# A change to a kernel

A Trainium2 kernel in raw Bass. Each change is traced through the code before it is run; then its result is given, and at the end why.

## The inputs

From the reference program:

~~~python
kernel_name = 'mk_early_fusion_embed_d1_tok_img768_r4_24fd2d'
~~~

The reference program's inputs, by name, type and shape:

~~~text
x: float32 [64, 3, 84, 84]
x_txt: int32 [64, 32]
L0_tok_w0: float32 [12, 3, 3, 3]
L0_tok_s0: float32 [12]
L0_tok_b0: float32 [12]
L0_tok_wdw: float32 [588, 1, 3, 3]
L0_tok_sdw: float32 [588]
L0_tok_bdw: float32 [588]
L0_tok_wpw: float32 [588, 12, 1, 1]
L0_tok_spw: float32 [588]
L0_tok_bpw: float32 [588]
L0_tok_w1: float32 [48, 12, 4, 4]
L0_tok_s1: float32 [48]
L0_tok_b1: float32 [48]
L0_tok_w2: float32 [48, 48, 2, 2]
L0_tok_s2: float32 [48]
L0_tok_b2: float32 [48]
L0_tok_w3: float32 [192, 48, 2, 2]
L0_tok_s3: float32 [192]
L0_tok_b3: float32 [192]
L0_txt_embedding: float32 [50257, 192]
L0_txt_pos_encoding: float32 [1, 512, 192]
L0_txt_ln_g: float32 [4, 192]
L0_txt_ln_b: float32 [4, 192]
L0_txt_in_w: float32 [4, 576, 192]
L0_txt_conv_w: float32 [4, 288, 1, 3]
L0_txt_dt_w: float32 [4, 288, 288]
L0_txt_dt_b: float32 [4, 288]
L0_txt_out_w: float32 [4, 192, 288]
L0_txt_layer_scale: float32 [4, 192]
L0_txt_final_g: float32 [192]
L0_txt_final_b: float32 [192]
L0_attn_W_qkv: float32 [192, 4608]
L0_attn_b_qkv: float32 [4608]
L0_attn_W_proj: float32 [1536, 192]
L0_attn_b_proj: float32 [192]
L0_ffn_Wr: float32 [8, 192]
L0_ffn_Wi: float32 [8, 768, 192]
L0_ffn_bi: float32 [8, 768]
L0_ffn_Wo: float32 [8, 192, 768]
L0_ffn_bo: float32 [8, 192]
~~~

## The kernel

This version passes the check below. Parts that the changes do not touch are left out, as marked.

~~~python
from contextlib import ExitStack
import concourse.bass as bass
from concourse import mybir
F32 = mybir.dt.float32
F32R = mybir.dt.float32r
BF16 = mybir.dt.bfloat16
I32 = mybir.dt.int32
U32 = mybir.dt.uint32
ALU = mybir.AluOpType
ACT = mybir.ActivationFunctionType
AX_X = mybir.AxisListType.X
BATCH = 64
D = 192
HALF = D // 2
TEXT_LEN = 32
IMG_LEN = 25
SEQ = IMG_LEN + TEXT_LEN
TOKENS = BATCH * SEQ
EPS = 1e-5
LN2 = 0.6931471805599453
LAYERS = 4
# ... lines 22 to 25 left out
def text_stage(nc, io, wait_carrier):
# ... lines 27 to 33 left out
    IN, C = 2 * DI_CHUNKS, DI_CHUNKS
    with ExitStack() as ctx:
        def sb(name, shape, dt=F32):
            return ctx.enter_context(nc.sbuf_tensor("txt_sb_" + name, shape, dt))
        def ps(name, shape):
            return ctx.enter_context(nc.psum_tensor("txt_ps_" + name, shape, F32))
        def sem(name):
            return ctx.enter_context(nc.semaphore("txt_" + name))
# ... lines 42 to 48 left out
        taps = sb("taps", [HALF, LAYERS, C, 3])
# ... lines 50 to 74 left out
        const_loaded = sem("const_loaded")
# ... lines 76 to 103 left out
        scaled = sem("scaled")
        final_ready = sem("final_ready")
        h_stored = sem("h_stored")
# ... lines 107 to 402 left out
HEADS = 8
TILES = TOKENS // PAIR
SCALING = float(D) ** 0.5
def attention_stage(nc, io, rows, wait_carrier):
    GB = 4
    GT = GB * SEQ
# ... lines 409 to 411 left out
    BLOCKS = 2 * HEADS // 2 * 3
# ... lines 413 to 415 left out
    STAGES = 3
    PART = 4
# ... lines 418 to 421 left out
    BIG, SMALL = 128, D - 128
    PIECES_AT = ((0,), (1, 2), (3,), (4, 5))
    with ExitStack() as ctx:
        def sb(name, shape, dt=F32):
            return ctx.enter_context(nc.sbuf_tensor("att_sb_" + name, shape, dt))
        def ps(name, shape):
            return ctx.enter_context(nc.psum_tensor("att_ps_" + name, shape, F32))
        def sem(name):
            return ctx.enter_context(nc.semaphore("att_" + name))
# ... lines 431 to 469 left out
        const_loaded = sem("const_loaded")
# ... lines 471 to 645 left out
        def _(pe):
# ... lines 647 to 671 left out
            def project_values(group, piece):
# ... lines 673 to 679 left out
                mm.then_inc(v_done, 1)
            def scores(b, par, j):
# ... lines 682 to 688 left out
                mm.then_inc(scored, 1)
            def turn_probs(b, j):
# ... lines 691 to 696 left out
                last.then_inc(probs_turned, 1)
            def mix_values(b, j):
# ... lines 699 to 706 left out
                mm.then_inc(out_done, 1)
            def project_out(pair, pair_par):
# ... lines 709 to 715 left out
                mm.then_inc(proj_done, 1)
# ... lines 717 to 746 left out
            pe.wait_ge(const_loaded, 16 * 4)
# ... lines 748 to 762 left out
        def _(act):
# ... lines 764 to 767 left out
            def take_blocks(group, par, blocks):
                for blk in blocks:
# ... lines 770 to 777 left out
                    if third < 2:
                        act.activation(wide[:, 2 * cp + third, :], slot, ACT.Identity,
                                       bias=qk_b[:, blk:blk + 1]).then_inc(ring_read, 1)
                    else:
                        act.activation(narrow[:, 2 * cp, :], slot[0:SMALL, :], ACT.Identity,
                                       bias=qk_b[0:SMALL, blk:blk + 1])
                        act.activation(narrow[:, 2 * cp + 1, :], slot[SMALL:128, :], ACT.Identity,
                                       bias=qk_b[SMALL:128, blk:blk + 1]).then_inc(ring_read, 1)
            def take_mixed(b, pair, j):
# ... lines 787 to 793 left out
                for odd in range(2):
                    last = act.activation(outT_rest[odd * SMALL:(odd + 1) * SMALL, pair_par, :, tokens],
                                          mixed[0:SMALL, 1, odd:HEADS:2, :], ACT.Copy)
                last.then_inc(outT_ready, 1)
# ... lines 798 to 813 left out
            act.wait_ge(const_loaded, 16 * 4)
# ... lines 815 to 823 left out
        def _(dve):
# ... lines 825 to 854 left out
            def add_residual(pair, par, t):
                dve.wait_ge(proj_done, pair + 1)
                dve.tensor_tensor(h1[:, par, t, :], h1[:, par, t, :], proj_ps[:, 0:D], ALU.add).then_inc(h1_ready, 1)
# ... lines 858 to 866 left out
            def out_normalise(tile, par, t):
                dve.wait_ge(out_rstd_ready, tile + 1)
                dve.sem_inc(wait_carrier, 1)
                dve.tensor_scalar(rows[:, bass.ds(tile, 1), 0:D].rearrange("p t d -> p (t d)"), h1[:, par, t, :],
                                  out_mv[:, 0:1], out_rstd[:, 0:1], ALU.subtract, ALU.mult).then_inc(out_normed, 1)
# ... lines 872 to 886 left out
            def body(group, par, k):
                for j in range(GB):
# ... lines 889 to 914 left out
                    dve.tensor_reduce(row_sum[:], p, AX_X, ALU.add).then_inc(sum_step, 1)
                    dve.wait_ge(sum_step, b * 3 + 1)
                    dve.tensor_scalar(sum_scaled[:], row_sum[:], SCALING, None, ALU.mult).then_inc(sum_step, 1)
# ... lines 918 to 920 left out
                    dve.tensor_tensor(p, p, wide(inv_sum), ALU.mult).then_inc(probs_ready, 1)
# ... lines 922 to 929 left out
            dve.wait_ge(const_loaded, 16 * 4)
# ... lines 931 to 942 left out
            take_turned_probs(BATCH - 1)
            dve.wait_ge(h_biased, groups)
            add_residual(TILES - 1, 1, 1)
            out_statistics(TILES - 1, 1, 1)
            out_normalise(TILES - 1, 1, 1)
IMG = 84
GRID = 7
REG = IMG // GRID
C0, C1, C2 = 3, 12, 48
SETS = 10
PER_SET = 5
UNITS = 4
UI = 8
IN_ROWS = PER_SET * C0 * 3
# ... lines 957 to 962 stand in the diff
    Y0 = 2 + (REG + 2) * ROW_Y0
    RPX = REG * REG
    PIX = UI * RPX
    TAPS, SPOTS = 16, 9
    OUT = IMG // 4
    KEPT = OUT - 1
    BI = 2 * UI
# ... lines 970 to 999 stand in the diff
        def ps(name, shape):
            return ctx.enter_context(nc.psum_tensor("img_ps_" + name, shape, F32))
        def sem(name):
            return ctx.enter_context(nc.semaphore("img_" + name))
        eye = sb("eye", [128, 64])
        w0 = sb("w0", [128, 3, 64])
# ... lines 1006 to 1017 stand in the diff
        diag = sb("diag", [128, 2, 9, 64])
        acc = sb("acc", [128, ACCS, PIX])
        y1 = sb("y1", [128, 2, PIX])
        y1_pe = sb("y1_pe", [128, 2, PIX // 2])
# ... lines 1022 to 1040 stand in the diff
        dw_tap = sem("dw_tap")
        dw_done = sem("dw_done")
        y1_ready = sem("y1_ready")
        pw_done = sem("pw_done")
# ... lines 1045 to 1056 stand in the diff
            return slice(64 * h, 64 * h + 64)
        def shifted(tile, ky, kx):
            at = ky * ROW_Y0 + kx
            return tile[:, at:at + REG * ROW_Y0].rearrange("p (y g c) -> p y g c", g=UI, c=PITCH)
        def images(lanes, s, i, first, ky, kx):
            return shifted(y0[lanes, s % 2, i], ky, kx)[:, :, first:first + 2, 0:REG]
        def window(s, i, ky, kx):
            return shifted(y0[:, s % 2, i], ky, kx).rearrange("p y g c -> p (y g) c")[:, :, 0:REG]
        def by_tap(lanes, j, bank):
            return y2[lanes, 2 * j + bank].rearrange("p (d n) -> p d n", d=4)[:, :, 0:2 * REG * 3].rearrange(
# ... lines 1067 to 1074 stand in the diff
            def load_x(n):
                if n >= UNITS * SETS:
                    return
                s, i = divmod(n, UNITS)
                if n >= 2:
                    before = divmod(n - 2, UNITS)
                    sp.wait_ge(ring_filled, ring_at["conv0", before[0], before[1], 1] + 1)
# ... lines 1082 to 1088 stand in the diff
                sp.wait_ge(taps_stored[b], 32 * (s + 1))
                if s >= 1:
                    sp.wait_ge(ring_filled, ring_at["conv1", s - 1, b] + 1)
                src = io["img_taps"][b].rearrange("h (r k c) (t n) -> k c t (h r) n", k=2, c=C1 // 2, t=TAPS)
                for k in range(2):
                    sp.dma_start(cols[:, b, k], src[k].rearrange("c t r n -> (c t) r n")).then_inc(cols_loaded[b], 16)
# ... lines 1095 to 1111 stand in the diff
                at = UNITS * (s + 1) + 2
                load_x(at)
                load_x(at + 1)
                if s >= 1:
                    store_taps(s - 1, 0)
                load_x(at + 2)
                if s >= 1:
                    load_cols(s - 1, 0)
                if s < SETS:
                    swap(s)
                if s >= 1:
                    store_taps(s - 1, 1)
# ... lines 1124 to 1145 stand in the diff
                k = ring_at[use]
                if k >= 2:
                    pe.wait_ge(ring_emptied, k - 1)
                return ring[:, k % 2]
            def conv0(s, i):
                n = UNITS * s + i
                pe.wait_ge(x_loaded[n % 2], 32 * (n // 2 + 1))
                for j in range(2):
                    out = enter("conv0", s, i, j)
                    for dx in range(3):
                        for h, c in QUADS:
                            at = (4 * j + 2 * c) * XI
                            rows = x[64 * h:64 * h + IN_ROWS, n % 2, at:at + 2 * XI].rearrange("p (r c) -> p r c", c=REG + 2)
                            mm = pe.matmul(out[full_half(c), h, 0:2 * RPX], w0[64 * h:64 * h + IN_ROWS, dx, :],
                                           rows[:, :, dx:dx + REG], start=(dx == 0), stop=(dx == 2))
# ... lines 1161 to 1167 stand in the diff
                    for c, h in QUADS:
                        mm = pe.matmul(out[full_half(h), c, 0:2 * RPX], diag[half(c), s % 2, t, :],
# ... lines 1170 to 1180 stand in the diff
                else:
# ... lines 1182 to 1188 stand in the diff
                        else:
                            src = y1[half(c), (PE_UNIT * s + i) % 2].rearrange("p (y g c) -> p y g c", g=UI, c=REG)[:, :, at:at + 2]
                        pe.matmul(by_tap(full_half(h), j, c), w, split_x(src), start=True, stop=False)
                    for c, h in QUADS:
                        if i == PE_UNIT and c != h:
                            src = shifted(y0_swapped[half(c)], 1, 1)[:, :, 4 * j + 2 * c:4 * j + 2 * c + 2, 0:REG]
                        elif i == PE_UNIT:
                            src = images(half(c), s, i, 4 * j + 2 * c, 1, 1)
                        else:
                            src = images(half(c), s, i, 4 * j + 2 * h, 1, 1)
                        mm = pe.matmul(by_tap(full_half(h), j, c), eye[half(c), :], split_x(src), start=False, stop=True)
                mm.then_inc(pw_done, 1)
            def conv1(s, b):
                pe.wait_ge(cols_loaded[b], 32 * (s + 1))
                out = enter("conv1", s, b)
                for bank in range(2):
                    for k in range(2):
                        for side in range(2):
                            spots = cols[:, b, k, side * PER_SET:(side + 1) * PER_SET, bank * UI * SPOTS:(bank + 1) * UI * SPOTS]
# ... lines 1208 to 1255 stand in the diff
                for j in range(2):
# ... lines 1257 to 1263 stand in the diff
            def gelu_depthwise(s, i):
                m = PE_UNIT * s + i
# ... lines 1266 to 1285 stand in the diff
                    src = y2[:].rearrange("p b (d n) -> p b d n", d=4)[:, :, :, 0:2 * REG * 3].rearrange(
                        "p b d (g v w e) -> p w b d g v e", v=3, w=4, e=3)[:, dy]
                    last = act.activation(dst, src, ACT.Gelu, bias=par[:, s, P_BPW:P_BPW + 1])
                last.then_inc(taps_ready, 1)
            def take_conv1(s, b):
                k = ring_at["conv1", s, b]
                act.wait_ge(ring_filled, k + 1)
                for bank in range(2):
                    src = ring[:, k % 2, bank, 0:PER_SET * UI * SPOTS].rearrange("p (f y x) -> p f y x", y=3, x=3 * PER_SET)
                    at = b * BI + bank * UI
                    for ry in range(GRID):
                        r0, r1 = max(PER_SET * s, GRID * ry), min(PER_SET * (s + 1), GRID * (ry + 1))
                        if r0 >= r1:
                            continue
                        ny, x0 = min(3, KEPT - 3 * ry), 3 * (r0 - GRID * ry)
                        nx, from_x = min(3 * (r1 - r0), KEPT - x0), 3 * (r0 - PER_SET * s)
                        dst = z1[:, at:at + UI].rearrange("p f (y x) -> p f y x", x=KEPT)[:, :, 3 * ry:3 * ry + ny, x0:x0 + nx]
# ... lines 1303 to 1346 stand in the diff
                        m = PE_UNIT * s + i
                        out = acc[:, m % ACCS, :].rearrange("p (n c) -> p n c", c=REG)
                        w = par[:, s, P_DW + 3 * ky + kx:P_DW + 3 * ky + kx + 1]
                        src = window(s, i, ky, kx)
                        if k == 0:
                            dve.wait_ge(ring_emptied, ring_at["conv0", s, i, 1] + 1)
                            if m >= ACCS:
                                dve.wait_ge(y1_ready, m - ACCS + 1)
                            done = dve.tensor_scalar(out, src, w, None, ALU.mult)
                        else:
# ... lines 1357 to 1370 stand in the diff
ROW = D + 2
SLOT = 128
SLOTS = (2 * TOKENS + EXPERTS * (SLOT - 1)) // SLOT
REGION = TOKENS + SLOT
SPARE = EXPERTS * REGION
def routing_stage(nc, io, best, slots):
    BT = ROUTE_TILES
    NB = TILES // BT
    BE = BT * EXPERTS
    with ExitStack() as ctx:
        def sb(name, shape, dt=F32):
            return ctx.enter_context(nc.sbuf_tensor("rt_sb_" + name, shape, dt))
        def ps(name, shape):
            return ctx.enter_context(nc.psum_tensor("rt_ps_" + name, shape, F32))
        def sem(name):
            return ctx.enter_context(nc.semaphore("rt_" + name))
# ... lines 1387 to 1394 left out
        zeros = sb("zeros", [128, D])
        pad_rows = sb("pad_rows", [128, ROW])
        second = sb("second", [PAIR, TILES, ROW])
        rows = (best, second)
# ... lines 1399 to 1408 left out
        before = sb("before", [PAIR, TILES + 1, EXPERTS])
# ... lines 1410 to 1431 left out
        const_loaded = sem("const_loaded")
# ... lines 1433 to 1456 left out
        def _(sp):
            for dst, name in ((ident, "ident"), (router_w, "router_w"), (earlier, "earlier"), (token_no, "token_no"),
                              (pad_no, "pad_no"), (region_at, "region_at"), (slot_no, "slot_no")):
                sp.dma_start(dst[:], io[name]).then_inc(const_loaded, 16)
            sp.wait_ge(consts_set, 3)
            sp.dma_start(io["out"][TOKENS:TOKENS + SLOT], zeros[:]).then_inc(zeros_stored, 16)
# ... lines 1463 to 1465 left out
            for e in range(EXPERTS):
                at = sp.value_load(pad_at[0:1, e:e + 1], min_val=e * REGION, max_val=e * REGION + TOKENS)
                sp.dma_start(io["dispatch"][bass.ds(at, SLOT), :], pad_rows[:]).then_inc(pads_stored, 16)
# ... lines 1469 to 1471 left out
        def _(pool):
            pool.iota(number[:], pattern=[[1, EXPERTS]], base=0, channel_multiplier=0,
                      allow_small_or_imprecise_dtypes=True).then_inc(consts_set, 1)
            pool.memset(zeros[:], 0.0).then_inc(consts_set, 1)
            pool.memset(pad_rows[:], 0.0).then_inc(consts_set, 1)
            pool.wait_ge(consts_set, 3)
            def dispatch(b):
# ... lines 1479 to 1482 left out
                for t in range(b * BT, (b + 1) * BT):
                    for k in range(2):
                        pool.indirect_dma_start(io["dispatch"], bass.IndirectOffsetOnAxis(dest[:, k, t:t + 1], 0),
                                                rows[k][:, t, :], None).then_inc(scattered, 16)
# ... lines 1487 to 1490 left out
        def _(pe):
            pe.wait_ge(const_loaded, 16 * 7)
            def turn(t):
                if t >= 2:
                    pe.wait_ge(xnT_ready, t - 1)
                for h in range(2):
                    last = pe.transpose(turned_ps[:, t % 2, h * PAIR:(h + 1) * PAIR],
                                        best[:, t, h * HALF:(h + 1) * HALF], ident[0:PAIR, 0:PAIR])
                last.then_inc(turned, 1)
            def logits_of(t):
# ... lines 1501 to 1504 left out
                for h in range(2):
                    mm = pe.matmul(logits_ps[:, b % 2, i * EXPERTS:(i + 1) * EXPERTS], xnT[:, t % 2, h, :],
                                   router_w[:, h, :], start=(h == 0), stop=(h == 1))
                mm.then_inc(logits_done, 1)
            def count(b):
                at = slice(b * BT, (b + 1) * BT)
# ... lines 1511 to 1529 left out
        def _(act):
            def ratio_of(b):
                at = slice(b * BT, (b + 1) * BT)
                act.wait_ge(gap_ready, b + 1)
                act.activation(ratio[:, at], gap[:, at], ACT.Exp).then_inc(ratio_ready, 1)
# ... lines 1535 to 1544 left out
        def _(dve):
# ... lines 1546 to 1551 left out
            def route(b):
# ... lines 1553 to 1561 left out
                dve.tensor_tensor(gap[:, at], top[:, at, 1], top[:, at, 0], ALU.subtract).then_inc(gap_ready, 1)
# ... lines 1563 to 1570 left out
                dve.tensor_tensor(either[:, at], picked[:, 0], picked[:, 1], ALU.add).then_inc(either_ready, 1)
# ... lines 1572 to 1582 left out
                dve.tensor_tensor(place[:], place_ps[:, b % 2, 0:BE].rearrange("p (t e) -> p t e", e=EXPERTS),
                                  region_at[:], ALU.add).then_inc(place_read, 1)
# ... lines 1585 to 1591 left out
                dve.tensor_copy(dest[:, :, at], dest_f[:]).then_inc(dest_ready, 1)
            dve.memset(before[:, 0, :], 0.0).then_inc(before_ready, 1)
            dve.wait_ge(before_ready, 1)
            dve.wait_ge(consts_set, 3)
            dve.wait_ge(const_loaded, 16 * 7)
# ... lines 1597 to 1628 left out
def expert_stage(nc, io, slots, wait_carrier):
# ... lines 1630 to 1633 left out
    HB = FB // 2
    with ExitStack() as ctx:
        def sb(name, shape, dt=F32):
            return ctx.enter_context(nc.sbuf_tensor("moe_sb_" + name, shape, dt))
        def ps(name, shape):
            return ctx.enter_context(nc.psum_tensor("moe_ps_" + name, shape, F32))
        def sem(name):
            return ctx.enter_context(nc.semaphore("moe_" + name))
# ... lines 1642 to 1724 left out
        def _(pool):
            def add(s, i, k):
# ... lines 1727 to 1731 left out
                pool.indirect_dma_start(io["out"], bass.IndirectOffsetOnAxis(x[:, i, D:D + 1].bitcast(U32), 0),
                                        result[:, i % 2, :], None, compute_op=ALU.add).then_inc(added, 16)
# ... lines 1734 to 1736 left out
        def _(pe):
            def turn(s, i, k):
# ... lines 1739 to 1741 left out
                for h in range(2):
                    last = pe.transpose(turned_ps[:, i % 2, h * SLOT:(h + 1) * SLOT],
                                        x[:, i, h * HALF:(h + 1) * HALF], ident[:])
                last.then_inc(turned, 1)
            def up(s, i, k):
                pe.wait_ge(up_loaded[i % 2], use_of_pair(i, k) * 32)
                pe.wait_ge(xT_ready, s + 1)
                for b in range(2):
                    if reached(s, 2):
                        pe.wait_ge(hidden_ready, (s - 2) * FB + (b + 1) * HB)
                    for m in range(b * HB, (b + 1) * HB):
                        for h in range(2):
                            mm = pe.matmul(up_ps[:, (i % 2) * 2 + b, (m - b * HB) * SLOT:(m - b * HB + 1) * SLOT],
                                           up_w[:, i % 2, h, m * 128:(m + 1) * 128], xT[:, i % 2, h, :],
                                           start=(h == 0), stop=(h == 1))
                    mm.then_inc(up_done, 1)
            def down_of(s, i, k):
# ... lines 1759 to 1762 left out
                for m in range(FB):
                    mm = pe.matmul(down_ps[:, i % 2, 0:D], hidden[:, i % 2, m, :],
                                   down[:, i % 2, m * D:(m + 1) * D], start=(m == 0), stop=(m == FB - 1))
                mm.then_inc(down_done, 1)
# ... lines 1767 to 1787 left out
        def _(act):
            def gelu(s, i, k):
# ... lines 1790 to 1792 left out
                for m in range(FB):
                    if m % HB == 0:
                        act.wait_ge(up_done, s * 2 + (m // HB + 1))
                    act.activation(hidden[:, i % 2, m, :],
                                   up_ps[:, (i % 2) * 2 + m // HB, (m % HB) * SLOT:(m % HB + 1) * SLOT], ACT.Gelu,
                                   bias=up_b[:, i % 2, m:m + 1]).then_inc(hidden_ready, 1)
            over_slots(act, gelu)
        @block.vector
        def _(dve):
# ... lines 1802 to 1807 left out
            def weigh(s, i, k):
# ... lines 1809 to 1812 left out
                dve.tensor_tensor(biased[:, i % 2], down_ps[:, i % 2, 0:D], down[:, i % 2, FB * D:(FB + 1) * D],
                                  ALU.add).then_inc(bias_added, 1)
# ... lines 1815 to 1838 left out
def build_program(nc, io):
    with nc.semaphore("wait_carrier") as wait_carrier:
        image_stage(nc, io, wait_carrier)
        text_stage(nc, io, wait_carrier)
        with nc.sbuf_tensor("slots", [1, 3, SLOTS], I32) as slots:
            with nc.sbuf_tensor("rows", [PAIR, TILES, ROW], F32) as rows:
                attention_stage(nc, io, rows, wait_carrier)
                routing_stage(nc, io, rows, slots)
            expert_stage(nc, io, slots, wait_carrier)
def _layouts(a):
# ... lines 1849 to 1876 left out
    pw = a["L0_attn_W_proj"].reshape(HEADS, D, D)
# ... lines 1878 to 1886 left out
        for dy in range(3):
# ... lines 1888 to 1890 left out
    for i in range(UNITS):
        for h in range(2):
            for e in range(UI):
                j, c, odd = e // 4, e % 4 // 2, e % 2
                image = 32 * c + UI * i + 4 * j + 2 * h + odd if i == PE_UNIT else 32 * h + UI * i + e
                img_x[:, i, h, :, e] = patches[:, :, image]
    out["img_x"] = img_x.reshape(SETS * UNITS, 2, IN_ROWS, UI * XI)
    w0 = np.zeros((2, 64, 3, 64), f)
    for r in range(PER_SET):
        w0[:, r * 9:(r + 1) * 9, :, r * C1:(r + 1) * C1] = a["L0_tok_w0"].transpose(1, 2, 3, 0).reshape(9, 3, C1)
    out["img_w0"] = w0.reshape(128, 3, 64)
    def on_lanes(v):
        return np.tile(np.pad(v, ((0, 64 - LANES), (0, 0))), (2, 1))
    out["img_sb0"] = on_lanes(np.tile(np.stack([a["L0_tok_s0"], a["L0_tok_b0"]], 1), (PER_SET, 1)))
    def by_region(v):
        return np.pad(v.reshape(GRID * GRID, C1, -1), ((0, 1), (0, 0), (0, 0))).reshape(SETS, LANES, -1)
    par = np.concatenate([by_region(a["L0_tok_wdw"]), by_region(a["L0_tok_sdw"]), by_region(a["L0_tok_bdw"]), by_region(a["L0_tok_bpw"])], 2)
    out["img_par"] = on_lanes(par.transpose(1, 0, 2).reshape(LANES, -1)).reshape(128, SETS, -1)
    wpw = by_region(a["L0_tok_wpw"]).reshape(SETS, PER_SET, C1, C1)
    spw = by_region(a["L0_tok_spw"]).reshape(SETS, PER_SET, C1)
    pw = np.zeros((2, 2, 64, SETS, 64), f)
    for r in range(PER_SET):
# ... lines 1913 to 1933 stand in the diff
    down_b = np.broadcast_to(a["L0_ffn_bo"][:, None, :], (EXPERTS, P, D))
    out["up_b"] = a["L0_ffn_bi"].reshape(EXPERTS, F // P, P).transpose(0, 2, 1)
    out["down_w"] = np.concatenate([down_w, down_b], 2)
    out["earlier"] = np.stack([np.triu(np.ones((PAIR, PAIR)), 1), np.ones((PAIR, PAIR))], 1).astype(np.float32)
    out["token_no"] = np.arange(TOKENS, dtype=np.int32).reshape(TILES, PAIR).T
    out["pad_no"] = (TOKENS + np.arange(SLOT, dtype=np.int32))[:, None]
    starts = np.arange(EXPERTS, dtype=np.float32) * REGION
    out["region_at"] = np.broadcast_to(starts, (PAIR, ROUTE_TILES, EXPERTS))
    out["slot_no"] = np.arange(SLOTS, dtype=np.float32)[None]
    return {name: np.ascontiguousarray(v) for name, v in out.items()}
def kernel(**inputs):
# ... lines 1945 to 1949 left out
    io = {name: nc.dram_tensor("in_" + name, v.shape, mybir.dt.from_np(v.dtype), kind="ExternalInput").ap()
          for name, v in arrays.items()}
    io["out"] = nc.dram_tensor("out_dram", (TOKENS + SLOT, D), F32, kind="ExternalOutput").ap()
    io["h"] = nc.dram_tensor("h_dram", (TOKENS, D), F32).ap()
    io["v"] = nc.dram_tensor("v_dram", (TOKENS, HEADS * D), F32).ap()
    io["img_taps"] = nc.dram_tensor("img_taps_dram", (2, 2, LANES, 16 * 2 * UI * 9), F32).ap()
    io["dispatch"] = nc.dram_tensor("dispatch_dram", (SPARE + SLOT, ROW), F32).ap()
# ... lines 1957 to 1959 left out
~~~

## The check

Each version is built for the chip and then run in the instruction-level simulator with its race detector on. The run must end, and the outputs must be finite and agree with the reference within bounds. A version can fail by a data race, a semaphore race, a deadlock, NaN or inf, wrong values, a read of memory that it has not written, or a refusal by the build. The simulator fills memory that was never written with NaN and refuses most reads of bytes that still belong to an earlier tile. The race detector takes semaphore waits and drains, with what follows from them, as order. Queue order serves between TensorE's matmuls and transposes, except in the row-tile case below; on another engine it does not order a compute instruction's write after an earlier compute instruction's read, whatever the distance. It also counts as data races, when nothing orders them, two engines on one PSUM bank and 32-partition quadrant, reads included; two matmuls from different row tiles of one tiling mode into one bank and quadrant; and two Pool instructions in which different Q7 cores both read or both write the same 16 partitions, the cores being counted from each operand's start partition. A wait on an engine's compute instruction covers its earlier compute instructions. Most reads of SBUF or PSUM bytes last written under another tensor's name are refused, padding included.

## Change 1, to the kernel above

~~~diff
--- before.py
+++ after.py
@@ -957,6 +957,7 @@
 LANES = PER_SET * C1
 XI = REG * (REG + 2)
 PE_UNIT = UNITS - 1
+ONES_ROW = (1.0, 16.0)
 def image_stage(nc, io, wait_carrier):
     PITCH = REG + 1
     ROW_Y0 = UI * PITCH
@@ -970,30 +971,47 @@
     RUN = BI * SPOTS
     P_DW, P_SDW, P_BDW, P_BPW, P_LEN = 0, 9, 10, 11, 12
     ORDER = [(1, 1)] + [(i // 3, i % 3) for i in range(9) if i != 4]
-    ACCS = 4
+    ACCS = 5
+    OUT_X = 5
     QUADS = [(0, 0), (0, 1), (1, 0), (1, 1)]
-    ring_at = {}
+    LAST = SETS - 1
+    LATE = 3
+    STRIP = OUT_X * BATCH // 4
+    CONV2_AFTER = {4: 0, 6: 1, 7: 2}
+    ring_at, pw_at = {}, {}
     def enter_ring(*use):
         ring_at[use] = len(ring_at)
+    def enter_pw(s, i):
+        pw_at[s, i] = len(pw_at)
     for i in range(UNITS):
         for j in range(2):
             enter_ring("conv0", 0, i, j)
-    for s in range(SETS + 1):
+    for s in range(SETS):
         if s >= 1:
             enter_ring("dw", s - 1, 0)
         if s >= 2:
-            enter_ring("conv1", s - 2, 1)
+            enter_ring("conv1", s - 2, 0)
+        if s - 1 in CONV2_AFTER:
+            enter_ring("conv3", CONV2_AFTER[s - 1])
         for i in range(UNITS):
             if s >= 1 and i == 2:
                 enter_ring("dw", s - 1, 1)
+                if s >= 2:
+                    enter_ring("conv1", s - 2, 1)
+            if s >= 1:
+                enter_pw(s - 1, i)
             if s + 1 < SETS:
                 for j in range(2):
                     enter_ring("conv0", s + 1, i, j)
-        if s >= 1:
-            enter_ring("conv1", s - 1, 0)
-    enter_ring("conv1", SETS - 1, 1)
-    def pw_at(s, i):
-        return UNITS * s + i
+        if s in CONV2_AFTER:
+            enter_ring("conv2", CONV2_AFTER[s])
+    for j in range(2):
+        enter_ring("dw", LAST, j)
+    for i in (PE_UNIT, 0, 1, 2):
+        enter_pw(LAST, i)
+    for use in (("conv1", LAST - 1, 0), ("conv1", LAST - 1, 1), ("conv2", LATE), ("conv1", LAST, 0), ("conv3", LATE),
+                ("conv1", LAST, 1), ("conv2", LATE + 1), ("conv3", LATE + 1)):
+        enter_ring(*use)
     with ExitStack() as ctx:
         def sb(name, shape, dt=F32):
             return ctx.enter_context(nc.sbuf_tensor("img_sb_" + name, shape, dt))
@@ -1006,12 +1024,11 @@
         sb0 = sb("sb0", [128, 2])
         w1 = sb("w1", [96, 2, 64])
         sb1 = sb("sb1", [128, 2])
-        w2 = sb("w2", [128, 4, 128])
+        w2 = sb("w2", [128, 4, 64])
         sb2 = sb("sb2", [128, 2])
         w3 = sb("w3", [128, 4, D])
-        sb3 = sb("sb3", [128, 2, D])
         par = sb("par", [128, SETS, P_LEN])
-        pw_w = sb("pw_w", [128, 2, SETS, 64])
+        pw_w = sb("pw_w", [128, SETS, 64])
         x = sb("x", [128, 2, UI * XI])
         y0 = sb("y0", [128, 2, UNITS, Y0])
         y0_swapped = sb("y0_swapped", [128, Y0])
@@ -1022,19 +1039,21 @@
         taps = sb("taps", [128, 2, TAPS, RUN])
         cols = sb("cols", [96, 2, 2, 2 * PER_SET, RUN])
         z1 = sb("z1", [128, BATCH // 2, KEPT * KEPT])
+        z2 = sb("z2", [128, 4, 2 * STRIP])
+        early_tok = sb("tok", [STRIP, 2, 2, D])
+        last_tok = y1[0:STRIP, 0, 0:4 * D].rearrange("p (c a d) -> p c a d", c=2, a=2)
+        pw_scale = taps[:, 0].rearrange("p t n -> p (t n)")[:, 0:SETS * 64].rearrange("p (s n) -> p s n", s=SETS)
+        scale3 = taps[:, 1].rearrange("p t n -> p (t n)")[:, 0:D]
         ring = ps("ring", [128, 2, 2, 512])
         y2 = ps("y2", [128, 4, 512])
-        tok = y0[0:4 * IMG_LEN].rearrange("p a u n -> p (a u n)")[:, 0:16 * D].rearrange("p (n d) -> p n d", d=D)
-        scaled = acc[0:4 * IMG_LEN].rearrange("p a n -> p (a n)")[:, 0:4 * D].rearrange("p (n d) -> p n d", d=D)
-        z2 = taps[:].rearrange("p b t n -> p (b t n)")[:, 0:4 * 32 * IMG_LEN].rearrange("p (t n) -> p t n", t=4)
         x_loaded = [sem(f"x_loaded_{b}") for b in range(2)]
         conv0_weights_loaded = sem("conv0_weights_loaded")
         par_loaded = sem("par_loaded")
         const_loaded = sem("const_loaded")
         even_pads_set = sem("even_pads_set")
         odd_pads_set = sem("odd_pads_set")
-        pw_scaled = sem("pw_scaled")
-        diag_ready = sem("diag_ready")
+        weights_scaled = sem("weights_scaled")
+        diag_loaded = [sem("diag_loaded_even"), sem("diag_loaded_odd")]
         ring_filled = sem("ring_filled")
         ring_emptied = sem("ring_emptied")
         y0_swap_done = sem("y0_swap_done")
@@ -1045,12 +1064,9 @@
         taps_ready = sem("taps_ready")
         taps_stored = [sem("taps_stored_0"), sem("taps_stored_1")]
         cols_loaded = [sem("cols_loaded_0"), sem("cols_loaded_1")]
-        conv2_done = sem("conv2_done")
-        z2_ready = sem("z2_ready")
-        conv3_done = sem("conv3_done")
-        tok_scaled = sem("tok_scaled")
-        tok_ready = sem("tok_ready")
         h_stored = sem("h_stored")
+        def tok(k):
+            return last_tok if k == LATE + 1 else early_tok[:]
         def half(h):
             return slice(64 * h, 64 * h + LANES)
         def full_half(h):
@@ -1067,8 +1083,6 @@
                 "p d (g y e) -> p g y e d", g=2, e=3)
         def split_x(view):
             return view.rearrange("p y g (e d) -> p g y e d", d=4)
-        def last_ps(n):
-            return y2[0:4 * IMG_LEN, n % 4, 0:D]
         block = ctx.enter_context(nc.Block())
         @block.sync
         def _(sp):
@@ -1082,7 +1096,7 @@
                 for h in range(2):
                     sp.dma_start(x[64 * h:64 * h + IN_ROWS, n % 2], io["img_x"][n, h]).then_inc(x_loaded[n % 2], 16)
             def store_taps(s, b):
-                sp.wait_ge(taps_ready, pw_at(s, 2 * b + 1) + 1)
+                sp.wait_ge(taps_ready, max(pw_at[s, 2 * b], pw_at[s, 2 * b + 1]) + 1)
                 for h in range(2):
                     sp.dma_start(io["img_taps"][b, h], taps[half(h), b].rearrange("p t n -> p (t n)")).then_inc(taps_stored[b], 16)
             def load_cols(s, b):
@@ -1095,17 +1109,30 @@
             def swap(s):
                 sp.wait_ge(ring_emptied, ring_at["conv0", s, PE_UNIT, 1] + 1)
                 if s >= 1:
-                    sp.wait_ge(pw_done, pw_at(s - 1, PE_UNIT) + 1)
+                    sp.wait_ge(pw_done, pw_at[s - 1, PE_UNIT] + 1)
                 for h in range(2):
                     sp.dma_start(y0_swapped[half(h)], y0[half(1 - h), s % 2, PE_UNIT]).then_inc(y0_swap_done, 16)
+            def load_diag(s):
+                if s >= 2:
+                    sp.wait_ge(ring_filled, ring_at["dw", s - 2, 1] + 1)
+                sp.dma_start(diag[:, s % 2], io["img_diag"][s]).then_inc(diag_loaded[s % 2], 16)
+            def store_tokens(k):
+                sp.wait_ge(ring_emptied, ring_at["conv3", k] + 1)
+                rows = io["h"].rearrange("(a c f t) d -> a c f t d", a=2, c=2, t=SEQ)
+                for c in range(2):
+                    for a in range(2):
+                        sp.dma_start(rows[a, c, :, k * OUT_X:(k + 1) * OUT_X], tok(k)[:, c, a].rearrange("(f t) d -> f t d", t=OUT_X)
+                                     ).then_inc(h_stored, 16)
             load_x(0)
             for dst, name in ((w0, "img_w0"), (sb0, "img_sb0")):
                 sp.dma_start(dst[:], io[name]).then_inc(conv0_weights_loaded, 16)
             load_x(1)
-            for dst, name in ((par, "img_par"), (pw_w, "img_pw"), (eye, "img_eye")):
-                sp.dma_start(dst[:], io[name]).then_inc(par_loaded, 16)
-            for dst, name in ((w1, "img_w1"), (sb1, "img_sb1"), (w2, "img_w2"), (sb2, "img_sb2"), (w3, "img_w3"), (sb3, "img_sb3")):
+            for dst, name in ((par[:], "img_par"), (pw_w[:], "img_pw"), (pw_scale, "img_pw_scale"), (w3[:], "img_w3"), (scale3, "img_scale3")):
+                sp.dma_start(dst, io[name]).then_inc(par_loaded, 16)
+            for dst, name in ((eye, "img_eye"), (w1, "img_w1"), (sb1, "img_sb1"), (w2, "img_w2"), (sb2, "img_sb2")):
                 sp.dma_start(dst[:], io[name]).then_inc(const_loaded, 16)
+            load_diag(0)
+            load_diag(1)
             for n in range(2, 2 + UNITS):
                 load_x(n)
             for s in range(SETS + 1):
@@ -1124,22 +1151,19 @@
                 load_x(at + 3)
                 if s >= 1:
                     load_cols(s - 1, 1)
-            rows = io["h"].rearrange("(a q g t) d -> q g t a d", a=2, g=4, t=SEQ)
-            for q in range(8):
-                sp.wait_ge(tok_ready, 2 * q + 2)
-                for g in range(4):
-                    sp.dma_start(rows[q, g, 0:IMG_LEN], tok[g * IMG_LEN:(g + 1) * IMG_LEN, 2 * q:2 * q + 2, :]).then_inc(h_stored, 16)
-            sp.wait_ge(h_stored, 16 * 32)
+                if 2 <= s + 1 < SETS:
+                    load_diag(s + 1)
+                if s - 1 in CONV2_AFTER:
+                    store_tokens(CONV2_AFTER[s - 1])
+            store_tokens(LATE)
+            store_tokens(LATE + 1)
+            sp.wait_ge(h_stored, 16 * 4 * OUT_X)
         @block.gpsimd
         def _(pool):
             pool.memset(y0[:, 1].rearrange("p u n -> p (u n)"), 0.0).then_inc(odd_pads_set, 1)
-            pool.wait_ge(par_loaded, 48)
-            pool.tensor_tensor(pw_w[:, 0], pw_w[:, 0], pw_w[:, 1], ALU.mult).then_inc(pw_scaled, 1)
-            for s in range(SETS):
-                if s >= 2:
-                    pool.wait_ge(ring_filled, ring_at["dw", s - 2, 1] + 1)
-                pool.tensor_tensor(diag[:, s % 2], eye[:].unsqueeze(1).to_broadcast([128, 9, 64]),
-                                   par[:, s, P_DW:P_DW + 9].unsqueeze(2).to_broadcast([128, 9, 64]), ALU.mult).then_inc(diag_ready, 1)
+            pool.wait_ge(par_loaded, 16 * 5)
+            pool.tensor_tensor(pw_w[:], pw_w[:], pw_scale, ALU.mult).then_inc(weights_scaled, 1)
+            pool.tensor_tensor(w3[:], w3[:], scale3.unsqueeze(1).to_broadcast([128, 4, D]), ALU.mult).then_inc(weights_scaled, 1)
         @block.tensor
         def _(pe):
             def enter(*use):
@@ -1161,7 +1185,7 @@
                     mm.then_inc(ring_filled, 1)
             def depthwise(s, j):
                 if j == 0:
-                    pe.wait_ge(diag_ready, s + 1)
+                    pe.wait_ge(diag_loaded[s % 2], 16 * (s // 2 + 1))
                     pe.wait_ge(ring_emptied, ring_at["conv0", s, PE_UNIT, 1] + 1)
                 out = enter("dw", s, j)
                 for t in range(9):
@@ -1170,11 +1194,11 @@
                                        images(half(c), s, PE_UNIT, 4 * j + 2 * h, t // 3, t % 3), start=(t == 0), stop=(t == 8))
                 mm.then_inc(ring_filled, 1)
             def pointwise(s, i):
-                m = pw_at(s, i)
+                m = pw_at[s, i]
                 if m >= 1:
                     pe.wait_ge(taps_ready, m)
                 if m == 0:
-                    pe.wait_ge(pw_scaled, 1)
+                    pe.wait_ge(weights_scaled, 2)
                 if i == PE_UNIT:
                     pe.wait_ge(ring_emptied, ring_at["dw", s, 1] + 1)
                     pe.wait_ge(y0_swap_done, 32 * (s + 1))
@@ -1182,7 +1206,7 @@
                     pe.wait_ge(y1_ready, PE_UNIT * s + i + 1)
                 for j in range(2):
                     for c, h in QUADS:
-                        w = pw_w[half(c), 0, s, :]
+                        w = pw_w[half(c), s, :]
                         at = 4 * j + 2 * h
                         if i == PE_UNIT:
                             src = y1_pe[half(c), j, 2 * h * RPX:(2 * h + 2) * RPX].rearrange("p (y g c) -> p y g c", g=2, c=REG)
@@ -1208,48 +1232,60 @@
                             mm = pe.matmul(out[full_half(side), bank, 0:PER_SET * UI * SPOTS].rearrange("p (n r e) -> p r n e", r=PER_SET, e=3),
                                            w1[:, k, :], spots.rearrange("p r (n e) -> p r n e", e=3), start=(k == 0), stop=(k == 1))
                 mm.then_inc(ring_filled, 1)
+            def conv2(k):
+                out = enter("conv2", k)
+                z = z1[:].rearrange("p f (y x) -> p y f x", x=KEPT)
+                for t in range(4):
+                    for a, c in QUADS:
+                        y = 4 * k + t // 2
+                        mm = pe.matmul(out[full_half(c), a, 0:4 * STRIP], w2[full_half(a), t, :],
+                                       z[full_half(a), y:y + 3:2, 16 * c:16 * c + 16, t % 2:t % 2 + 19:2], start=(t == 0), stop=(t == 3))
+                mm.then_inc(ring_filled, 1)
+            def conv3(k):
+                pe.wait_ge(ring_emptied, ring_at["conv2", k] + 1)
+                out = enter("conv3", k)
+                for a in range(2):
+                    for t in range(4):
+                        for c in range(2):
+                            mm = pe.matmul(out[0:STRIP, c, a * D:(a + 1) * D], z2[full_half(c), t, a * STRIP:(a + 1) * STRIP],
+                                           w3[full_half(c), t, :], start=(t == 0), stop=(t == 3))
+                mm.then_inc(ring_filled, 1)
             pe.wait_ge(conv0_weights_loaded, 32)
             for i in range(UNITS):
                 conv0(0, i)
-            pe.wait_ge(const_loaded, 16 * 6)
-            for s in range(SETS + 1):
+            pe.wait_ge(const_loaded, 16 * 5)
+            for s in range(SETS):
                 if s >= 1:
                     depthwise(s - 1, 0)
                 if s >= 2:
-                    conv1(s - 2, 1)
+                    conv1(s - 2, 0)
+                if s - 1 in CONV2_AFTER:
+                    conv3(CONV2_AFTER[s - 1])
                 for i in range(UNITS):
+                    if s >= 1 and i == 2:
+                        depthwise(s - 1, 1)
+                        if s >= 2:
+                            conv1(s - 2, 1)
                     if s >= 1:
-                        if i == 2:
-                            depthwise(s - 1, 1)
                         pointwise(s - 1, i)
                     if s + 1 < SETS:
                         conv0(s + 1, i)
-                if s >= 1:
-                    conv1(s - 1, 0)
-            conv1(SETS - 1, 1)
-            z = z1[:].rearrange("p b (y x) -> p b y x", x=KEPT)
-            for i in range(8):
-                if i == 0:
-                    pe.wait_ge(ring_emptied, len(ring_at))
-                if i >= 4:
-                    pe.wait_ge(z2_ready, i - 3)
-                for t in range(4):
-                    mm = pe.matmul(ring[:, i // 2 % 2, i % 2, 0:400], w2[:, t, :],
-                                   z[:, 4 * i:4 * i + 4, t // 2:t // 2 + 19:2, t % 2:t % 2 + 19:2],
-                                   start=(t == 0), stop=(t == 3))
-                mm.then_inc(conv2_done, 1)
-            for n in range(16):
-                q, a = divmod(n, 2)
-                pe.wait_ge(z2_ready, q + 1)
-                if n == 0:
-                    pe.wait_ge(taps_ready, UNITS * SETS)
-                if n >= 4:
-                    pe.wait_ge(tok_scaled, n - 3)
-                at = q * 4 * IMG_LEN
-                for t in range(4):
-                    mm = pe.matmul(last_ps(n), z2[64 * a:64 * a + 64, t, at:at + 4 * IMG_LEN],
-                                   w3[64 * a:64 * a + 64, t, :], start=(t == 0), stop=(t == 3))
-                mm.then_inc(conv3_done, 1)
+                if s in CONV2_AFTER:
+                    conv2(CONV2_AFTER[s])
+            depthwise(LAST, 0)
+            depthwise(LAST, 1)
+            pointwise(LAST, PE_UNIT)
+            conv1(LAST - 1, 0)
+            pointwise(LAST, 0)
+            pointwise(LAST, 1)
+            conv1(LAST - 1, 1)
+            pointwise(LAST, 2)
+            conv2(LATE)
+            conv1(LAST, 0)
+            conv3(LATE)
+            conv1(LAST, 1)
+            conv2(LATE + 1)
+            conv3(LATE + 1)
         @block.scalar
         def _(act):
             def take_conv0(s, i):
@@ -1257,7 +1293,7 @@
                     k = ring_at["conv0", s, i, j]
                     act.wait_ge(ring_filled, k + 1)
                     if s >= 2 and j == 0:
-                        act.wait_ge(pw_done, pw_at(s - 2, i) + 1)
+                        act.wait_ge(pw_done, pw_at[s - 2, i] + 1)
                     dst = shifted(y0[:, s % 2, i], 1, 1)[:, :, 4 * j:4 * j + 4, 0:REG].rearrange("p y (h g) c -> p h g y c", h=2)
                     src = ring[:, k % 2, :, 0:2 * RPX].rearrange("p h (g y c) -> p h g y c", y=REG, c=REG)
                     act.activation(dst, src, ACT.Gelu, scale=sb0[:, 0:1], bias=sb0[:, 1:2]).then_inc(ring_emptied, 1)
@@ -1266,20 +1302,20 @@
                 act.wait_ge(dw_done, m + 1)
                 if m >= 2:
                     before = divmod(m - 2, PE_UNIT)
-                    act.wait_ge(pw_done, pw_at(*before) + 1)
+                    act.wait_ge(pw_done, pw_at[before] + 1)
                 act.activation(y1[:, m % 2, :], acc[:, m % ACCS, :], ACT.Gelu, scale=par[:, s, P_SDW:P_SDW + 1],
                                bias=par[:, s, P_BDW:P_BDW + 1]).then_inc(y1_ready, 1)
             def take_depthwise(s, j):
                 k = ring_at["dw", s, j]
                 act.wait_ge(ring_filled, k + 1)
                 if s >= 1 and j == 0:
-                    act.wait_ge(pw_done, pw_at(s - 1, PE_UNIT) + 1)
+                    act.wait_ge(pw_done, pw_at[s - 1, PE_UNIT] + 1)
                 act.activation(y1_pe[:, j].rearrange("p (b n) -> p b n", b=2), ring[:, k % 2, :, 0:2 * RPX], ACT.Gelu,
                                scale=par[:, s, P_SDW:P_SDW + 1], bias=par[:, s, P_BDW:P_BDW + 1]).then_inc(ring_emptied, 1)
             def make_taps(s, i):
                 b, at = i // 2, i % 2 * UI * SPOTS
-                act.wait_ge(pw_done, pw_at(s, i) + 1)
-                if i % 2 == 0 and s >= 1:
+                act.wait_ge(pw_done, pw_at[s, i] + 1)
+                if s >= 1:
                     act.wait_ge(taps_stored[b], 32 * s)
                 for dy in range(4):
                     dst = taps[:, b, 4 * dy:4 * dy + 4, at:at + UI * SPOTS].rearrange("p d (b g v e) -> p b d g v e", b=4, v=3, e=3)
@@ -1303,44 +1339,69 @@
                         last = act.activation(dst, src[:, :, 0:ny, from_x:from_x + nx], ACT.Gelu,
                                               scale=sb1[:, 0:1], bias=sb1[:, 1:2])
                 last.then_inc(ring_emptied, 1)
+            def take_conv2(k):
+                act.wait_ge(ring_filled, ring_at["conv2", k] + 1)
+                for a in range(2):
+                    src = ring[:, ring_at["conv2", k] % 2, a, 0:4 * STRIP].rearrange("p (d n e) -> p d n e", d=2, e=2)
+                    dst = z2[:, :, a * STRIP:(a + 1) * STRIP].rearrange("p (d e) n -> p d n e", d=2)
+                    last = act.activation(dst, src, ACT.Gelu, scale=sb2[:, 0:1], bias=sb2[:, 1:2])
+                last.then_inc(ring_emptied, 1)
+            def take_conv3(k):
+                act.wait_ge(ring_filled, ring_at["conv3", k] + 1)
+                if 1 <= k <= LATE:
+                    act.wait_ge(h_stored, 16 * 4 * k)
+                act.activation(tok(k).rearrange("p c a d -> p c (a d)"), ring[0:STRIP, ring_at["conv3", k] % 2, :, 0:2 * D],
+                               ACT.Identity).then_inc(ring_emptied, 1)
             act.wait_ge(conv0_weights_loaded, 32)
             act.wait_ge(even_pads_set, 1)
             for i in range(UNITS):
                 take_conv0(0, i)
             act.wait_ge(odd_pads_set, 1)
-            act.wait_ge(par_loaded, 48)
-            act.wait_ge(const_loaded, 16 * 6)
-            for s in range(SETS + 1):
+            act.wait_ge(par_loaded, 16 * 5)
+            act.wait_ge(const_loaded, 16 * 5)
+            for s in range(SETS):
                 if s >= 1:
                     gelu_depthwise(s - 1, 0)
                     take_depthwise(s - 1, 0)
                     gelu_depthwise(s - 1, 1)
                 if s >= 2:
-                    take_conv1(s - 2, 1)
+                    take_conv1(s - 2, 0)
+                if s - 1 in CONV2_AFTER:
+                    take_conv3(CONV2_AFTER[s - 1])
                 for i in range(UNITS):
+                    if s >= 1 and i == 2:
+                        take_depthwise(s - 1, 1)
+                        if s >= 2:
+                            take_conv1(s - 2, 1)
                     if s >= 1:
-                        if i == 2:
-                            take_depthwise(s - 1, 1)
                         make_taps(s - 1, i)
                     if s + 1 < SETS:
                         take_conv0(s + 1, i)
                     if s >= 1 and i == 0:
                         gelu_depthwise(s - 1, 2)
-                if s >= 1:
-                    take_conv1(s - 1, 0)
-            take_conv1(SETS - 1, 1)
-            for i in range(8):
-                act.wait_ge(conv2_done, i + 1)
-                src = ring[:, i // 2 % 2, i % 2, 0:400].rearrange("p (a d x e) -> p d a x e", d=2, x=5, e=2)
-                at = 4 * i * IMG_LEN
-                dst = z2[:, :, at:at + 4 * IMG_LEN].rearrange("p (d e) (a x) -> p d a x e", d=2, x=5)
-                for dy in range(2):
-                    last = act.activation(dst[:, dy], src[:, dy], ACT.Gelu, scale=sb2[:, 0:1], bias=sb2[:, 1:2])
-                last.then_inc(z2_ready, 1)
+                if s in CONV2_AFTER:
+                    take_conv2(CONV2_AFTER[s])
+            take_depthwise(LAST, 0)
+            take_depthwise(LAST, 1)
+            make_taps(LAST, PE_UNIT)
+            gelu_depthwise(LAST, 0)
+            gelu_depthwise(LAST, 1)
+            take_conv1(LAST - 1, 0)
+            make_taps(LAST, 0)
+            gelu_depthwise(LAST, 2)
+            make_taps(LAST, 1)
+            take_conv1(LAST - 1, 1)
+            make_taps(LAST, 2)
+            take_conv2(LATE)
+            take_conv1(LAST, 0)
+            take_conv3(LATE)
+            take_conv1(LAST, 1)
+            take_conv2(LATE + 1)
+            take_conv3(LATE + 1)
         @block.vector
         def _(dve):
             dve.memset(y0[:, 0].rearrange("p u n -> p (u n)"), 0.0).then_inc(even_pads_set, 1)
-            dve.wait_ge(par_loaded, 48)
+            dve.wait_ge(par_loaded, 16 * 5)
             for s in range(SETS):
                 for k, (ky, kx) in enumerate(ORDER):
                     for i in range(PE_UNIT):
@@ -1357,14 +1418,6 @@
                             dve.wait_ge(dw_tap, 8 * PE_UNIT * s + PE_UNIT * (k - 1) + i + 1)
                             done = dve.scalar_tensor_tensor(out, src, w, out, ALU.mult, ALU.add)
                         done.then_inc(dw_tap if k < 8 else dw_done, 1)
-            for n in range(16):
-                dve.wait_ge(conv3_done, n + 1)
-                if n >= 4:
-                    dve.wait_ge(tok_ready, n - 3)
-                rows = slice(0, 4 * IMG_LEN)
-                dve.tensor_tensor(scaled[:, n % 4, :], last_ps(n), sb3[rows, 0, :], ALU.mult).then_inc(tok_scaled, 1)
-                dve.wait_ge(tok_scaled, n + 1)
-                dve.tensor_tensor(tok[:, n, :], scaled[:, n % 4, :], sb3[rows, 1, :], ALU.add).then_inc(tok_ready, 1)
 EXPERTS = 8
 F = 768
 ROUTE_TILES = 4
@@ -1913,21 +1966,31 @@
         own = slice(r * C1, (r + 1) * C1)
         pw[0, :, own, :, own] = wpw[:, r].transpose(2, 0, 1)
         pw[1, :, own, :, own] = spw[None, :, r]
-    out["img_pw"] = pw.transpose(1, 2, 0, 3, 4).reshape(128, 2, SETS, 64)
+    out["img_pw"], out["img_pw_scale"] = pw.reshape(2, 128, SETS, 64)
+    diag = np.zeros((SETS, 2, 64, 9, 64), f)
+    for lane in range(LANES):
+        diag[:, :, lane, :, lane] = par[:, None, lane, :9]
+    out["img_diag"] = diag.reshape(SETS, 128, 9, 64)
     out["img_eye"] = on_lanes(np.eye(LANES, 64, dtype=f))
     w1 = a["L0_tok_w1"].transpose(1, 2, 3, 0).reshape(2, 96, C2).transpose(1, 0, 2)
     out["img_w1"] = np.pad(w1, ((0, 0), (0, 0), (0, 64 - C2)))
     def padded_pair(s, b):
         return np.tile(np.pad(np.stack([s, b], 1), ((0, 64 - C2), (0, 0))), (2, 1))
     out["img_sb1"] = padded_pair(a["L0_tok_s1"], a["L0_tok_b1"])
-    out["img_sb2"] = padded_pair(a["L0_tok_s2"], a["L0_tok_b2"])
-    w2 = np.zeros((2, 64, 4, 2, 64), f)
-    for k in range(2):
-        w2[k, :C2, :, k, :C2] = a["L0_tok_w2"].transpose(1, 2, 3, 0).reshape(C2, 4, C2)
-    out["img_w2"] = w2.reshape(128, 4, 128)
-    w3 = np.pad(a["L0_tok_w3"].transpose(1, 2, 3, 0).reshape(C2, 4, D), ((0, 64 - C2), (0, 0), (0, 0)))
+    sb2 = padded_pair(a["L0_tok_s2"], a["L0_tok_b2"])
+    sb2[[C2, 64 + C2]] = ONES_ROW
+    out["img_sb2"] = sb2
+    w2 = np.zeros((64, 4, 64), f)
+    w2[:C2, :, :C2] = a["L0_tok_w2"].transpose(1, 2, 3, 0).reshape(C2, 4, C2)
+    out["img_w2"] = np.tile(w2, (2, 1, 1))
+    w3 = np.zeros((64, 4, D), f)
+    w3[:C2] = a["L0_tok_w3"].transpose(1, 2, 3, 0).reshape(C2, 4, D)
+    w3[C2, 0] = a["L0_tok_b3"]
     out["img_w3"] = np.tile(w3, (2, 1, 1))
-    out["img_sb3"] = np.broadcast_to(np.stack([a["L0_tok_s3"], a["L0_tok_b3"]])[None], (128, 2, D))
+    scale3 = np.ones((64, D), f)
+    scale3[:C2] = a["L0_tok_s3"]
+    scale3[C2] = 1 / ONES_ROW[1]
+    out["img_scale3"] = np.tile(scale3, (2, 1))
     out["router_w"] = a["L0_ffn_Wr"].reshape(EXPERTS, 2, HALF).transpose(2, 1, 0)
     out["up_w"] = a["L0_ffn_Wi"].reshape(EXPERTS, F, 2, HALF).transpose(0, 3, 2, 1).reshape(EXPERTS, HALF, 2 * F)
     down_w = a["L0_ffn_Wo"].reshape(EXPERTS, D, F // P, P).transpose(0, 3, 2, 1).reshape(EXPERTS, P, -1)
~~~

### Trace

1. Hunks in order.
 - `ONES_ROW`: a new constant.
 - Ring plan: `ACCS` becomes 5, `OUT_X = 5`, `STRIP = 5*64/4 = 80`. `ring_at` gains "conv2" and "conv3" uses, conv1 moves, and `pw_at` becomes a dict with a special order for the last set.
 - Tensors: `w2` halves, `sb3` goes, `pw_w` halves, `z2` and `tok` become real tensors. `last_tok` views `y1`; `pw_scale` and `scale3` view `taps`.
 - Semaphores: `weights_scaled` and `diag_loaded[2]` come in; the `pw_scaled`, `diag_ready`, conv2, z2, conv3 and tok ones go.
 - SP: `load_diag`, `store_tokens`, new load lists and counts.
 - Pool: scales `pw_w` and `w3`; the diag products go.
 - PE: `conv2`, `conv3`, interleaved order, a separate tail.
 - ACT: `take_conv2`, `take_conv3`, the same interleaving.
 - DVE: the token scaling loop goes.
 - Host: `img_pw_scale`, `img_diag`, the ones row, `img_scale3`.

2. SBUF space. REG=12, PIX=1152, ROW_Y0=104, Y0=1458, XI=168, RUN=144. Bytes per partition: eye 256, w0 768, sb0/1/2 24, w1 512, w2 1024, w3 3072, par 480, pw_w 2560, x 10752, y0 46656, swapped 5832, diag 4608, acc 23040, y1 9216, y1_pe 4608, taps 18432, cols 23040, z1 51200, z2 2560, tok 3072. The sum is 211712. About 208 KiB is 212992, so it fits narrowly. PSUM is `ring` 4 banks plus `y2` 4 banks, which is 8.

3. Do the views in `taps` get overwritten early? Pool waits `par_loaded` 80 (five DMAs), reads both scales and raises `weights_scaled` to 2. The first pointwise waits for 2, and `make_taps` waits `pw_done`. The overwrite is therefore ordered after the reads. 640 and 192 elements both fit in 2304.

4. Diag. `load_diag(s)` for s>=2 waits for the `dw, s-2, 1` fill, and PE waits `16*(s//2+1)` on the parity semaphore. For s=0 that is 16, for s=5 it is 48 on odd, for s=9 it is 80. Each parity gets five DMAs, and the next one starts only after the previous was consumed. Closed. The host array `(SETS, 2, 64, 9, 64)` takes `par[:, None, lane, :9]` as (10,1,9), which broadcasts.

5. Numerics of the new tail. Row `C2` of `sb2` is scale 1, bias 16; the w2 column there is zero, so GELU(16) is 16, times `b3/16` gives b3 once, in t=0 only. `s3` is folded into w3. The conv2 free size is 2*16*10 = 320, and `(d n e)` with n=80 matches `z2`. The conv3 output is 80 partitions with 384 columns per bank.

6. Bank rules. In conv2, row tile `a` writes bank `a`; in conv3, row tile `c` writes bank `c`. Different row tiles never share a bank inside one use. In conv3 the a=0 group of a bank ends before the a=1 `start`, so no open group loses its bits.

7. Ring order on PE, ACT and the plan. For a middle s=5: dw(4,0), conv1(3,0), conv3(0), conv0(6,0..1,·), dw(4,1), conv1(3,1), conv0(6,2..3,·). All three lists agree. Tail: dw(9,0), dw(9,1), conv1(8,0), conv1(8,1), conv2(3), conv1(9,0), conv3(3), conv1(9,1), conv2(4), conv3(4). Again all agree, with one `ring_emptied` per use, so the count cannot drift.

8. Who writes `z1` before conv2 reads it? conv2(k) reads rows 4k to 4k+3, and `take_conv1` writes three rows per region row. conv2(0) needs rows 0..3, regions to 13, sets 0..2; at the end of s=4, conv1 has reached set 2. conv2(1) needs regions to 20, set 4, issued at s=6. conv2(2) needs regions to 27, set 5, issued at s=7. The needed sets are issued. Ordering comes from `enter`: `pe.wait_ge(ring_emptied, k - 1)` covers uses 0..k-2. The use just before each of these is a conv0, so the needed conv1 is k-2 or older, and these three close.

9. Is the same true in the tail? conv2(LATE) follows conv1(8,1) directly in the ring. With conv2(3) at index k, conv1(8,1) is k-1, and the wait stops at k-2, conv1(8,0). `take_conv1(8,1)` writes images `b*BI`.. = 16..31. Set 8 is regions 40..44; for ry=5, r0=40, r1=42, x0=15, nx=5, rows 15..17. conv2(3) with t//2=1 has y=13 and reads rows 13 and 15; c=1 reads images 16..31 and x up to 19. The bytes overlap at row 15, x 15..19.

10. Does the pointwise between them order it? `pointwise(LAST, 2)` has m=39 (order PE_UNIT, 0, 1, 2) and waits `taps_ready` 39, reached by `make_taps(LAST, 1)`. On ACT that comes before `take_conv1(LAST - 1, 1)`. Its `y1_ready` wait points to `gelu_depthwise(LAST, 2)`, earlier still. Neither covers the z1 write. `conv2` itself is printed whole and holds only the `enter` wait.

11. conv2(LATE + 1) repeats it with less between: PE issues `conv1(LAST, 1)` and then conv2(4). Its `enter` covers up to conv3(3), not conv1(9,1). Set 9 has regions 45..48, rows 18 and 19, images 16..31, and conv2(4) reads rows 16..19. ACT cannot begin that `take_conv1` before PE fills the ring, and PE has nothing else to wait for.

12. Remaining places. `z2` reuse: `take_conv2(4)` waits a fill that comes after conv3(3) on PE. `last_tok` overwrites y1 buffer 0: its ring wait follows all pointwise matmuls. `tok` reuse waits `h_stored` 64k, all stores so far. `store_tokens` splits the SBUF partitions `(f t)`. The Trainium skill's DMA page warns that a later dim stepping partitions mis-addresses on the chip; how the simulator reads this view is not settled by the printed lines.

13. Weighing. The missing order in steps 9 to 11 holds on every schedule: PE's read of `z1` and ACT's write have no semaphore path between them. Stale or NaN values may follow, but the unordered pair is the root. The partition split in step 12 is a secondary doubt. The forecast is a data race on `z1` between `take_conv1` and conv2 in the tail.

Verdict before the run: it fails with a data race (chance of passing: 6 in 100).

### Result

The version was refused by the build.

~~~text
AssertionError: Cannot rearrange SBTensorHandle or PSumTensorHandle across different partitions
  line 1894, in build_program: image_stage(nc, io, wait_carrier)
  line 1087, in image_stage: @block.sync
  line 1157, in _: store_tokens(CONV2_AFTER[s - 1])
  line 1124, in store_tokens: sp.dma_start(rows[a, c, :, k * OUT_X:(k + 1) * OUT_X], tok(k)[:, c, a].rearrange("(f t) d -> f t d", t=OUT_X)
~~~

## Trying a fix

Step 12 named it: `store_tokens` at line 1124 splits the 80 partitions of `tok(k)` as `(f t)`, which the assertion refuses. Ordering the strip position-first gives contiguous 16-partition slices, ten DMAs per call, not 80 single images. Steps 9 to 11 also stand: `conv2` needs preceding uses emptied.

~~~diff
--- before.py
+++ after.py
@@ -1119,9 +1119,9 @@
             def store_tokens(k):
                 sp.wait_ge(ring_emptied, ring_at["conv3", k] + 1)
-                rows = io["h"].rearrange("(a c f t) d -> a c f t d", a=2, c=2, t=SEQ)
+                rows = io["h"].rearrange("(a c f t) d -> c t f a d", a=2, c=2, t=SEQ)
+                n = BATCH // 4
                 for c in range(2):
-                    for a in range(2):
-                        sp.dma_start(rows[a, c, :, k * OUT_X:(k + 1) * OUT_X], tok(k)[:, c, a].rearrange("(f t) d -> f t d", t=OUT_X)
-                                     ).then_inc(h_stored, 16)
+                    for at in range(OUT_X):
+                        sp.dma_start(rows[c, k * OUT_X + at], tok(k)[at * n:(at + 1) * n, c]).then_inc(h_stored, 16)
             load_x(0)
             for dst, name in ((w0, "img_w0"), (sb0, "img_sb0")):
@@ -1158,5 +1158,5 @@
             store_tokens(LATE)
             store_tokens(LATE + 1)
-            sp.wait_ge(h_stored, 16 * 4 * OUT_X)
+            sp.wait_ge(h_stored, 16 * 2 * OUT_X * OUT_X)
         @block.gpsimd
         def _(pool):
@@ -1234,4 +1234,5 @@
                 mm.then_inc(ring_filled, 1)
             def conv2(k):
+                pe.wait_ge(ring_emptied, ring_at["conv2", k])
                 out = enter("conv2", k)
                 z = z1[:].rearrange("p f (y x) -> p y f x", x=KEPT)
@@ -1343,12 +1344,13 @@
                 act.wait_ge(ring_filled, ring_at["conv2", k] + 1)
                 for a in range(2):
-                    src = ring[:, ring_at["conv2", k] % 2, a, 0:4 * STRIP].rearrange("p (d n e) -> p d n e", d=2, e=2)
-                    dst = z2[:, :, a * STRIP:(a + 1) * STRIP].rearrange("p (d e) n -> p d n e", d=2)
-                    last = act.activation(dst, src, ACT.Gelu, scale=sb2[:, 0:1], bias=sb2[:, 1:2])
+                    src = ring[:, ring_at["conv2", k] % 2, a, 0:4 * STRIP].rearrange("p (d f x e) -> p d f x e", d=2, x=OUT_X, e=2)
+                    dst = z2[:, :, a * STRIP:(a + 1) * STRIP].rearrange("p (d e) (x f) -> p d f x e", d=2, x=OUT_X)
+                    for dy in range(2):
+                        last = act.activation(dst[:, dy], src[:, dy], ACT.Gelu, scale=sb2[:, 0:1], bias=sb2[:, 1:2])
                 last.then_inc(ring_emptied, 1)
             def take_conv3(k):
                 act.wait_ge(ring_filled, ring_at["conv3", k] + 1)
                 if 1 <= k <= LATE:
-                    act.wait_ge(h_stored, 16 * 4 * k)
+                    act.wait_ge(h_stored, 16 * 2 * OUT_X * k)
                 act.activation(tok(k).rearrange("p c a d -> p c (a d)"), ring[0:STRIP, ring_at["conv3", k] % 2, :, 0:2 * D],
                                ACT.Identity).then_inc(ring_emptied, 1)
~~~

`take_conv2` permutes the columns in free dimensions, so each store names 16 adjacent partitions and three matching dimensions. Ten stores per call make the counts 160k and finally 800. The `conv2` wait covers every earlier ring use, all emptied by ACT before it needs that fill, so no cycle arises. The token order and the engine blocks that the build had not yet reached are the remaining risks; the order recounts correctly, so passing is likelier than not. Chance of passing: 77 in 100.

The patched version passed the check.

The run confirms that the position-first strip builds and gives right values; the patched version was not run on a chip. The patch cures the fault. "not 80 single images" is false: storing by image takes 32 DMAs a call, or 64 with `a` apart. For k = 0 to 2 the `conv2` wait also covers the preceding `conv0`, more order than step 8 needs, giving up that overlap. No run tested this wait alone.

## Why change 1 failed

A `rearrange` of an SBUF or PSUM tensor may not go across its partitions, as a split of them does; the rule comes from the message. The Trainium skill's DMA page states a related limit of the chip: on the SBUF side a DMA takes the partition from dim 0 only, and later steps stay inside that partition's row. The earlier kernel stored by slicing, `tok[g * IMG_LEN:(g + 1) * IMG_LEN, 2 * q:2 * q + 2, :]`, so its partitions stayed in dim 0.

On a chip. The build refuses this version, so no program exists and nothing reaches a chip.

The trace in hindsight. Step 12 met the refused line and let it go: "how the simulator reads this view is not settled by the printed lines". It took for granted that the view would be built, and did not ask whether the builder allows splitting partitions.

Step 13 then ranked this as "a secondary doubt" below the race. A refusal comes before any run, so that order was wrong, and so was its forecast of a data race as the failure.

The race of steps 9 to 11 stands on recount: `enter` waits for uses up to k-2, while conv1(8,1) and conv1(9,1) are at k-1. It is likely a second fault, but the build stopped before any run could show it. The patched version closes it with `pe.wait_ge(ring_emptied, ring_at["conv2", k])`, which covers k-1 too.

To carry over. When a change adds a `rearrange` of an SBUF or PSUM tensor, in a store or elsewhere, check whether it splits dim 0, the partitions, or otherwise goes across them. The build can refuse that before any ordering question arises. Laying out the partitions so that each store takes a contiguous slice leaves the splitting to the DRAM side.
